# A change to a kernel

A Trainium2 kernel in raw Bass. Each change is traced through the code before it is run; then its result is given, and at the end why.

## The inputs

From the reference program:

~~~python
kernel_name = 'mk_decoder_postln_d1_seqx_r4_ecc4c3'
~~~

The reference program's inputs, by name, type and shape:

~~~text
x: float32 [32, 256, 256]
ctx_1024: float32 [32, 120, 256]
fside_1xSxS2_0: float32 [1, 256, 120]
L0_attn_Wq: float32 [256, 256]
L0_attn_Wk: float32 [16, 256]
L0_attn_Wv: float32 [16, 256]
L0_xattn_W1: float32 [256, 256]
L0_xattn_b1: float32 [256]
L0_xattn_W2: float32 [256, 256]
L0_xattn_b2: float32 [256]
L0_ffn_Wg: float32 [8, 256]
L0_ffn_W1: float32 [8, 1024, 256]
L0_ffn_b1: float32 [8, 1024]
L0_ffn_Wo: float32 [256, 512]
L0_ffn_bo: float32 [256]
~~~

## The kernel

This version passes the check below. Parts that the changes do not touch are left out, as marked.

~~~python
from contextlib import ExitStack
import numpy as np
import concourse.bass as bass
from concourse import mybir
F32 = mybir.dt.float32
BF16 = mybir.dt.bfloat16
F32R = mybir.dt.float32r
U32 = mybir.dt.uint32
ALU = mybir.AluOpType
ACT = mybir.ActivationFunctionType
AX = mybir.AxisListType
P = 128
# ... lines 13 to 17 left out
class Step:
    def __init__(self, j, r):
        self.j, self.r = j, r
    def back(self, k):
        return Step(self.j, self.r - k)
    @property
    def fixed(self):
        return isinstance(self.j, int)
    @property
    def n(self):
        return 4 * self.j + self.r
    @property
    def half(self):
        return 2 * self.j + self.r // 2
    @property
    def s2(self):
        return self.r % 2
# ... lines 35 to 40 stand in the diff
    NH = 16
    DK = D // NH
    DC = D // P
    QC = S // P
    E = io["wg_t"].shape[1]
    UNITS = 16
    SELF_SCALE = DK ** -0.5
    CROSS_SCALE = D ** -0.5
    GROUP = 4 * SC
    NGROUP = B // 4
    STRIDE = dram["stride"]
    def sb(name, shape, dt=F32):
        return ctx.enter_context(nc.sbuf_tensor(name, shape, dt))
    def ps(name, shape, dt=F32):
        return ctx.enter_context(nc.psum_tensor(name, shape, dt))
# ... lines 56 to 62 stand in the diff
    wk = sb("wk", [P, DC, KROWS])
    wv = sb("wv", [P, DC, DK])
    kstack = sb("kstack", [P, 4, S], BF16)
    att = sb("att", [P, 2, QC, D])
    xres = sb("xres", [P, 2, QC, D])
    att_t = sb("att_t", [P, 2, 2 * S])
    vaug = sb("vaug", [P, 4, QC, 32])
# ... lines 70 to 76 stand in the diff
    with (nc.sbuf_tensor("w1", [P, DC, D], F32) as w1, nc.sbuf_tensor("w2t", [P, DC, D], F32) as w2t,
          nc.sbuf_tensor("wc", [P, DC, D], F32) as wc, nc.sbuf_tensor("gram", [P, DC, D], F32) as gram,
          nc.sbuf_tensor("ctx_t", [P, DC, 2, GROUP], F32) as ctx_t):
        pass
    PT = 8
    probs = sb("probs", [P, PT, 2 * S])
    xt = sb("xt", [P, 2, DC, S])
    qpart = sb("qpart", [P, 2, 3, DC, S], BF16)
# ... lines 85 to 125 left out
    x2 = sb("x2", [P, 2, QC, ROW])
# ... lines 127 to 130 left out
    topf = sb("topf", [P, 2, QC, 2])
    gneg = sb("gneg", [P, 2, QC])
    gexp = sb("gexp", [P, 2, QC, E])
# ... lines 134 to 138 left out
    before = sb("before", [P, P], BF16)
    all_ones = sb("all_ones", [P, P], BF16)
    place = sb("place", [P, 2, QC, E])
# ... lines 142 to 144 left out
    PART = 512
    with nc.sbuf_tensor("part_raw", [P, 2, PART], F32) as part_raw:
# ... lines 147 to 168 left out
    sm = {n: sem(n) for n in names}
    def wait(eng, name, value):
        if isinstance(value, int) and value <= 0:
            return
        eng.wait_ge(sm[name], value)
    def done(b, per=1, k=None):
        k = per if k is None else k
        return per * b.n + k
    def active(b):
        return not b.fixed or 0 <= b.n < B
    def clamp(b):
        return Step(0, B - 1) if b.fixed and b.n >= B else b
    def pipeline(eng, step):
        for n in range(B + 7):
            step(Step(0, n))
    def load_context_group(eng, g):
        name = "ctx_group_odd" if g % 2 else "ctx_group_even"
        eng.dma_start(ctx_t[:, :, g % 2, :],
# ... lines 187 to 195 stand in the diff
    def draining(t):
        return t.n > B
    def att_bank(t, g):
        return psS[:, g] if draining(t) else psA
    def context_group(t, u):
        places = [(0, UNITS)] * 2 + [(n, k) for n in (1, 2) for k in (3, 8, 13)]
        return [g for g in range(NGROUP) if t.fixed and (t.n, u) == places[g]]
    def sync(sp):
# ... lines 204 to 219 left out
        def load_experts(t):
# ... lines 221 to 223 left out
            if t.n == B + 1:
                wait(sp, "kv_projected", B)
                wait(sp, "q_stored", 16 * B)
                wait(sp, "q_split", 2 * B)
                wait(sp, "k_split", B)
                load_low(6)
                load_low(7)
            if t.n == B + 3:
                wait(sp, "pv_done", 4 * B)
# ... lines 233 to 236 left out
                wait(sp, "mask_ready", B)
                wait(sp, "y1_ready", B)
                wait(sp, "att_transposed", 2 * B)
                for e in range(E // 2):
                    sp.dma_start(dram["w1_hi"][:, dram["piece"](e)].bitcast(F32), dram["w1_hi_parts"][:, dram["piece"](e)]
                                 ).then_inc(dram["w1_loaded"], 16)
            if t.n == B + 4:
                H2 = dram["b1"].shape[1] // E
                wait(sp, "cross_scored", B)
                sp.dma_start(dram["bo"][:, :], io["bo"].unsqueeze(0).to_broadcast([P, D])
                             ).then_inc(dram["biases_loaded"], 16)
                wait(sp, "score_link", B)
                sp.dma_start(dram["wo_raw"][:, :, :], io["wo_t"].rearrange("(c p) d -> p c d", p=P)
                             ).then_inc(dram["wo_loaded"], 16)
# ... lines 251 to 253 left out
        def load_low(e):
# ... lines 255 to 257 left out
            sp.dma_start(dram["w1_lo"][:, dram["piece"](e)].bitcast(F32), dram["w1_lo_parts"][:, dram["piece"](e)]
                         ).then_inc(dram["w1_loaded"], 16)
# ... lines 260 to 266 left out
        def store_parts(t):
            for k in weight_parts(t.n):
                sp.wait_ge(dram["part_split"], k + 1)
                sp.dma_start(dram["w1_lo_parts"][:, k * PART:(k + 1) * PART], part_lo[:, k % 2].bitcast(F32)
                             ).then_inc(dram[f"lo_stored{k % 2}"], 16)
# ... lines 272 to 277 stand in the diff
                sp.dma_start(xt[:, b.s2], io["x_t"][bass.ds(b.n, 1)].rearrange("o (c p) s -> p (o c) s", p=P)
                             ).then_inc(sm[f"xt_loaded{b.s2}"], 16)
        def step(t):
            load_xt(t)
            load_parts(t)
            if t.fixed and t.n == 0:
                load_setup()
            b = t.back(7)
            if active(b):
                wait(sp, "comb_ready", done(b))
                rows = dram["sum"].rearrange("(b s) d -> b s d", s=S)[bass.ds(b.n, 1)]
                sp.dma_start(rows.rearrange("o (c p) d -> p (o c) d", p=P), x2[:, b.s2, :, 0:D + E]
                             ).then_inc(sm[f"x2_stored{b.s2}"], 16)
            b = t.back(3)
            if active(b):
                wait(sp, "y1_ready", done(b.back(2)))
                sp.dma_start(xres[:, b.s2], io["x"][bass.ds(b.n, 1)].rearrange("o (c p) d -> p (o c) d", p=P)
                             ).then_inc(sm[f"xres_loaded{b.s2}"], 16)
            b = t.back(4)
            if active(b):
                wait(sp, "cross_out", done(b.back(2)))
                sp.dma_start(ctxv[:, b.s2], io["context"][bass.ds(b.n, 1)].rearrange("o k d -> (o k) d")
                             ).then_inc(sm[f"ctxv_loaded{b.s2}"], 16)
            if active(t):
                wait(sp, "q1_cast", done(t))
                wait(sp, "q_split", done(t, 2))
                sp.dma_start(dram["q"][t.s2].rearrange("t (c p) s -> p t c s", p=P), qpart[:, t.s2]
                             ).then_inc(sm["q_stored"], 16)
            b = t.back(2)
            if active(b):
                wait(sp, "m_copied", done(b))
                sp.dma_start(qstack[KROWS:KROWS + MROWS, b.s4], mrows[:, b.s2]).then_inc(sm[f"m_stacked{b.s2}"], 16)
            b = t
            if active(b):
                wait(sp, "q_stored", done(b, 16))
                wait(sp, "scored", done(b.back(4), UNITS))
                for i, part in enumerate(QPART):
                    sp.dma_start(qstack[i * DK:(i + 1) * DK, b.s4],
# ... lines 316 to 321 stand in the diff
    def drained(sp):
        for s in range(2):
            sp.wait_ge(sm[f"x2_stored{s}"], 16 * (B // 2))
            sp.wait_ge(sm[f"dispatched{s}"], 2 * QC * 16 * (B // 2))
    def gpsimd(pool):
        pool.memset(ident[:, :], 0.0).then_inc(sm["pool_chain"], 1)
# ... lines 328 to 330 left out
        pool.memset(all_ones[:, :], 1.0)
        pool.memset(before[:, :], 1.0)
# ... lines 333 to 339 stand in the diff
                  allow_small_or_imprecise_dtypes=True)
        pool.memset(vaug[:, :, :, :], 0.0).then_inc(sm["pool_chain"], 1)
        pool.wait_ge(sm["pool_chain"], 2)
        pool.memset(vaug[:, :, :, DK:DK + 1], 1.0)
        pool.affine_select(out=ident[:, :], in_=ident[:, :], compare_op=ALU.not_equal, fill=1.0, base=0,
                           pattern=[[-1, P]], channel_multiplier=1).then_inc(sm["pool_chain"], 1)
        pool.wait_ge(sm["pool_chain"], 3)
        pool.affine_select(out=before[:, :], in_=before[:, :], compare_op=ALU.is_gt, fill=0.0, base=0,
                           pattern=[[1, P]], channel_multiplier=-1)
# ... lines 349 to 354 stand in the diff
            pool.iota(number[:, :], pattern=[[1, number.shape[1]]], base=0, channel_multiplier=0,
                      allow_small_or_imprecise_dtypes=True)
            pool.memset(upper[:, :, :], 1.0).then_inc(sm["pool_chain"], 1)
# ... lines 358 to 364 stand in the diff
                           ).then_inc(dram["pads_stored"], 16)
            pool.dma_start(dram["lists"][E * STRIDE:E * STRIDE + E * P, :].rearrange("(k p) r -> p k r", p=P),
                           pad[:, E:, :]).then_inc(dram["pads_stored"], 16)
        def rstd(b, var, mv, vare, nmean, out, shift, ready, more=None):
# ... lines 369 to 371 left out
            pool.tensor_tensor(vare[:, b.s2], mv[:, b.s2, :, 1], eps_c[:, :], ALU.add)
            pool.tensor_tensor(nmean[:, b.s2], mv[:, b.s2, :, 0], neg_one[:, :], ALU.mult).then_inc(sm[ready], 1)
# ... lines 374 to 376 left out
            pool.tensor_tensor(shift[:, b.s2], nmean[:, b.s2], out[:, b.s2], ALU.mult).then_inc(sm[ready], 1)
# ... lines 378 to 380 left out
        def dispatch(b, c):
            for k in range(2):
                pool.indirect_dma_start(
                    out=dram["lists"], out_offset=bass.IndirectOffsetOnAxis(
                        ap=slots[:, b.s2, 2 * c + k:2 * c + k + 1], axis=0),
                    in_=x2[:, b.s2, c, :], in_offset=None).then_inc(sm[f"dispatched{b.s2}"], 16)
        def step(t):
            b7, b6, b4 = t.back(7), t.back(6), t.back(4)
            if active(b6) and draining(t):
                power(b6, vare2, rstd2, "rstd2_ready")
            elif active(b6):
                rstd(b6, "var2_ready", mv2, vare2, nmean2, rstd2, shift2, "rstd2_ready")
            if active(t):
                wait(pool, "q_rest", done(t))
                wait(pool, "q_stored", done(t.back(2), 16))
                pool.tensor_tensor(qpart[:, t.s2, 1], qrest[:, t.s2], one_c[:, :].unsqueeze(2).to_broadcast([P, DC, S]),
                                   ALU.mult).then_inc(sm["q_split"], 1)
                wait(pool, "slots_ready", done(b7))
                wait(pool, "q_split", 2 * t.n + 1)
                pool.tensor_tensor(qpart[:, t.s2, 2], qrest[:, t.s2], qpart[:, t.s2, 1], ALU.subtract
                                   ).then_inc(sm["q_split"], 1)
            if t.n == 0:
                expert_constants()
            if active(b7):
                if not active(t):
                    wait(pool, "slots_ready", done(b7))
                dispatch(b7, 0)
            if active(b4):
                wait(pool, "att_normed", done(b4, 2))
                wait(pool, f"xres_loaded{b4.s2}", 16 * b4.half + 16)
                pool.tensor_tensor(y1[:, b4.s2], att[:, b4.s2], xres[:, b4.s2], ALU.add).then_inc(sm["y1_ready"], 1)
            if active(b7):
                dispatch(b7, 1)
            if active(b4):
                if draining(t):
                    power(b4, vare1, rstd1, "rstd1_ready")
                    wait(pool, "score_link", done(b4.back(2)))
                else:
                    rstd(b4, "var1_ready", mv1, vare1, nmean1, rstd1, shift1, "rstd1_ready",
                         ("score_link", done(b4.back(2))))
                if t.fixed and t.n == 4:
                    wait(pool, "setup_loaded", 16 * 6)
                    wait(pool, "bias_copied", NGROUP)
                pool.tensor_tensor(mask_b[:, b4.s2], mask[:, :, :],
                                   keybias[:, bass.ds(b4.n * SC, SC)].unsqueeze(1).to_broadcast([P, QC, SC]), ALU.add
                                   ).then_inc(sm["mask_ready"], 1)
        pipeline(pool, step)
    def tensor(pe):
# ... lines 429 to 485 left out
        def att_transpose(t, g):
            b = t.back(4)
            wait(pe, "att_copied", 2 * b.n + g + 1)
            if draining(t):
                wait(pe, "max_reduced", UNITS * B)
# ... lines 491 to 510 left out
        def step(t):
# ... lines 512 to 627 left out
            if t.n == B + 5:
                keep_busy(80)
        pipeline(pe, step)
    def scalar(act):
        copy = nc.scalar.copy
        act.wait_ge(sm["consts_made"], 1)
        def round_part(k):
# ... lines 635 to 640 stand in the diff
        def copy_projections():
            act.wait_ge(sm["wc_product"], 1)
            for oc in range(DC):
# ... lines 644 to 667 left out
        def step(t):
            b2, b3, b4, b5, b6 = (t.back(k) for k in range(2, 7))
            for u in range(UNITS):
# ... lines 671 to 708 left out
                if u == 10 and active(b5):
                    wait(act, "cprob_transposed", done(b5))
                    wait(act, "cross_out", done(b5.back(2)))
                    copy(cprob_t[:, b5.s2], psB[0:SC, 0:S]).then_inc(sm["cprobt_copied"], 1)
                if u == 11 and active(b6):
                    wait(act, "gate_max", done(b6))
                    wait(act, "comb_ready", done(b6.back(2)))
# ... lines 716 to 721 left out
                if u == 12 and active(t):
# ... lines 723 to 726 left out
                    copy(kstack[0:KROWS, t.s4], psB[0:KROWS, 0:S]).then_inc(sm["kv_cast"], 1)
# ... lines 728 to 747 left out
    def vector(dve):
# ... lines 749 to 751 left out
        def copy_vectors():
            dve.wait_ge(sm["setup_loaded"], 16 * 6)
            dve.wait_ge(sm["c_product"], 1)
            v.tensor_tensor(cvec[:, :], psT[:, 0, 0:DC], b2c[:, :], ALU.add).then_inc(sm["wc_copied"], 1)
# ... lines 756 to 790 left out
        def split_max(b, k):
# ... lines 792 to 798 left out
            if k == 1:
                v.tensor_tensor(r, m, part[:, 0], ALU.subtract).then_inc(sm["m_link"], 1)
            elif k == 2:
                v.tensor_copy(part[:, 1], r).then_inc(sm["m_link"], 1)
            else:
                v.tensor_tensor(part[:, 2], r, part[:, 1], ALU.subtract).then_inc(sm["m_split"], 1)
        def own_rstd(b, mv, vare, out, shift, var, ready, k):
            if k == 0:
                wait(dve, var, done(b))
                v.tensor_scalar(vare[:, b.s2], mv[:, b.s2, :, 1], EPS, None, ALU.add).then_inc(sm[ready], 1)
# ... lines 809 to 858 left out
        def step(t):
            b1, b2, b4, b5, b6, b7 = (t.back(k) for k in (1, 2, 4, 5, 6, 7))
            gate = lambda k: dve.wait_ge(sm["gate_link"], done(b6, 7, k))
            for u in range(UNITS):
# ... lines 863 to 886 left out
                if u == 1 and active(b7):
                    wait(dve, "slot_link", 3 * b7.n + 2)
                    v.tensor_reduce(slotf[:, b7.s2], chosen[:, b7.s2], AX.X, ALU.add).then_inc(sm["slot_link"], 1)
# ... lines 890 to 903 left out
                if u == 4 and active(b5):
# ... lines 905 to 907 left out
                    v.scalar_tensor_tensor(cscore[:, b5.s2], psA[:, 0:QC * SC].rearrange("p (c k) -> p c k", c=QC),
                                           CROSS_SCALE, mask_b[:, b5.s2], ALU.mult, ALU.add).then_inc(sm["score_link"], 1)
# ... lines 910 to 934 left out
                if u == 10 and active(b6):
                    gate(2)
                    v.tensor_copy(topf[:, b6.s2], topi[:, b6.s2, :, 0:2]).then_inc(sm["gate_link"], 1)
# ... lines 938 to 957 left out
                if u == 12 and active(b6):
                    wait(dve, "gate_exp", done(b6))
                    v.scalar_tensor_tensor(gden[:, b6.s2], gsum[:, b6.s2], GATE_EPS, gtop[:, b6.s2, :, 0], ALU.mult,
                                           ALU.add).then_inc(sm["gate_link"], 1)
# ... lines 962 to 984 left out
                if u == 10:
                    for k in weight_parts(t.n):
                        dve.wait_ge(dram["part_rounded"], k + 1)
                        v.tensor_tensor(part_lo[:, k % 2], part_raw[:, k % 2], high_half(k).bitcast(F32), ALU.subtract
                                        ).then_inc(dram["part_split"], 1)
            if t.fixed and t.n == 0:
                copy_vectors()
            for g in context_group(t, UNITS):
                copy_keybias(g)
            if active(b6):
# ... lines 995 to 1005 stand in the diff
                now, then = base[:, b6.s2, :], base[:, 1 - b6.s2, :]
                v.tensor_tensor(place[:, b6.s2], count[:, 0:QC, :], now.unsqueeze(1).to_broadcast([P, QC, E]), ALU.add)
                v.tensor_tensor(then, count[:, QC, :], now, ALU.add).then_inc(sm["slot_link"], 1)
        pipeline(dve, step)
    return {"sync": sync, "drained": drained, "gpsimd": gpsimd, "tensor": tensor, "scalar": scalar, "vector": vector}
def experts(nc, ctx, io, dram):
    base, ident, neg_half, neg_one, eps_c = (dram[k] for k in ("base", "ident", "neg_half", "neg_one", "eps_c"))
    number, listbase, upper = dram["number"], dram["listbase"], dram["upper"]
    T = dram["sum"].shape[0]
    D = io["x"].shape[2]
    E, _, H2 = io["f1_t"].shape
# ... lines 1017 to 1023 stand in the diff
    PAIRS = T // (QC * P)
    def sb(name, shape, dt=F32):
        return ctx.enter_context(nc.sbuf_tensor(name, shape, dt))
# ... lines 1027 to 1039 stand in the diff
    below = sb("below", [P, E, E])
    upto = sb("upto", [P, E])
# ... lines 1042 to 1060 stand in the diff
    mv = sb("mv3", [P, 4, QC, 2])
    vare = sb("vare3", [P, 4, QC])
    rstd = sb("rstd3", [P, 4, QC])
    nmean = sb("nmean3", [P, 4, QC])
    shift = sb("shift3", [P, 4, QC])
    psX = ps("psX", [P, 2, 512])
    psHa = ps("psHa", [P, 2, 512])
# ... lines 1068 to 1081 stand in the diff
    def wait(eng, name, value):
        if isinstance(value, int) and value <= 0:
            return
        eng.wait_ge(sm[name], value)
# ... lines 1086 to 1102 stand in the diff
        with eng.Fori(2, PAIRS // 4) as j:
            for r in range(4):
# ... lines 1105 to 1111 stand in the diff
        eng.wait_ge(dram["pads_stored"], 32)
        eng.wait_ge(sm["pads_placed"], 1)
        for e in lists:
            row = eng.value_load(pad_tab[0:1, e:e + 1], min_val=0, max_val=(E - 1) * STRIDE + T)
            eng.dma_start(dram["lists"][bass.ds(row, P), :], dram["pad_rows"][e * P:(e + 1) * P, :]
                          ).then_inc(sm["pads_written"], 16)
    def sync(sp, drained):
        copy_pads(sp, range(0, E // 2))
        drained(sp)
        sp.wait_ge(sm["tables_ready"], 2)
# ... lines 1122 to 1130 stand in the diff
            wait(sp, "y_ready", done(t.back(4), QC))
# ... lines 1132 to 1138 stand in the diff
            load_x2(Step(0, n))
        for s in range(4):
            sp.wait_ge(sm[f"g_stored{s}"], 16 * ((TILES - s + 3) // 4))
        def pair_step(t):
            if active(t, PAIRS):
                load_rows(t)
                if not t.fixed or t.n >= 4:
                    load_x2(t)
        pair_pipeline(sp, pair_step)
# ... lines 1148 to 1172 stand in the diff
                wait(pool, "normed", done(b.back(4)))
                pool.tensor_tensor(vare[:, b.s4], mv[:, b.s4, :, 1], eps_c[:, :], ALU.add)
                pool.tensor_tensor(nmean[:, b.s4], mv[:, b.s4, :, 0], neg_one[:, :], ALU.mult
# ... lines 1176 to 1179 left out
                pool.tensor_tensor(shift[:, b.s4], nmean[:, b.s4], rstd[:, b.s4], ALU.mult
                                   ).then_inc(sm["rstd3_ready"], 1)
        pair_pipeline(pool, pair_step)
    def tensor(pe):
        mm = nc.tensor.matmul
        pe.wait_ge(sm["tables_ready"], 2)
        pe.wait_ge(dram["w1_loaded"], 16 * (E + E // 2))
# ... lines 1187 to 1195 left out
        def expert(w, e, first):
            return lambda k: w[:, bass.ds(e * (DC * H2) + (k * H2 + first), H)]
        def load_expert(i):
            return pe.value_load(exp_tab[0:1, bass.ds(i.n, 1)], min_val=0, max_val=E - 1)
        ahead = []
        def step(t):
            i = t.back(1)
# ... lines 1203 to 1212 stand in the diff
                wait(pe, "xet_rounded", done(i))
                wait(pe, "hb_ready", done(i.back(2)))
                product(psHb[:, i.s2, :], xet_hi[:, i.s2], xet_lo[:, i.s2], expert(w1_hi, e, H), expert(w1_lo, e, H), DC,
                        lambda: wait(pe, "xet_split", done(i))).then_inc(sm["b_product"], 1)
# ... lines 1217 to 1223 stand in the diff
            if isinstance(m, int) and m == 0:
                pe.wait_ge(dram["wo_split"], 1)
            wait(pe, "gt_rounded", m + 1)
            wait(pe, "y_ready", m - 1)
            product(psY[:, c, 0:D], gt_hi[:, c], gt_lo[:, c], lambda k: wo_hi[:, k], lambda k: wo_lo[:, k], HC,
                    lambda: wait(pe, "gt_split", m + 1)).then_inc(sm["y_product"], 1)
        def pair_step(t):
# ... lines 1231 to 1241 stand in the diff
                if c == 1 and active(t, PAIRS):
                    combine(QC * t.n, t, 0)
        pair_pipeline(pe, pair_step)
    def scalar(act):
        copy = nc.scalar.copy
        copy_pads(act, range(E // 2, E))
        act.wait_ge(dram["wo_loaded"], 16)
        copy(wo_hi[:, :, :], wo_raw[:, :, :]).then_inc(dram["wo_rounded"], 1)
        def step(t):
            if active(t):
                wait(act, "x_transposed", done(t))
                wait(act, "a_product", done(t.back(2)))
                copy(xet_hi[:, t.s2], psX[:, t.s2, 0:D]).then_inc(sm["xet_rounded"], 1)
            i = t.back(1)
            if active(i):
                wait(act, "hb_ready", done(i))
                wait(act, "g_ready", done(i.back(2)))
                nc.scalar.activation(sig[:, i.s2], hb[:, i.s2], ACT.Sigmoid).then_inc(sm["sig_ready"], 1)
        pipeline(act, step)
        def pair_step(t):
            for c in range(QC):
                if active(t, PAIRS):
                    wait(act, "g_transposed", QC * t.n + c + 1)
                    wait(act, "y_product", QC * t.n + c - 1)
                    copy(gt_hi[:, c], psG[:, c]).then_inc(sm["gt_rounded"], 1)
            b = t.back(3)
            if active(b, PAIRS):
                wait(act, "rstd3_ready", 3 * b.n + 3)
                wait(act, f"result_stored{b.s4}", ring(b))
# ... lines 1271 to 1278 left out
        for s in range(4):
            act.wait_ge(sm[f"result_stored{s}"], 16 * (PAIRS // 4))
    def vector(dve):
        v = nc.vector
        links = 0
        def link(ins):
            nonlocal links
            links += 1
            ins.then_inc(sm["table_link"], 1)
            dve.wait_ge(sm["table_link"], links)
        last = base[:, 0, :]
        v.tensor_copy(pad_tab[:, :], last).then_inc(sm["pads_placed"], 1)
# ... lines 1291 to 1295 left out
        v.tensor_scalar(skip[:, :], ntile[:, :], -float(P), float(STRIDE), ALU.mult, ALU.add)
        link(v.tensor_reduce(upto[:, :], below[:, :, :], AX.X, ALU.add))
        link(v.tensor_tensor(past[:, :, :], number[:, :].unsqueeze(2).to_broadcast([P, TILES, E]),
                             upto[:, :].unsqueeze(1).to_broadcast([P, TILES, E]), ALU.is_ge))
        link(v.tensor_tensor(past_skip[:, :, :], past[:, :, :], skip[:, :].unsqueeze(1).to_broadcast([P, TILES, E]),
                             ALU.mult))
        link(v.tensor_reduce(rowf[:, :], past_skip[:, :, :], AX.X, ALU.add))
        link(v.scalar_tensor_tensor(rowf[:, :], number[:, :], float(P), rowf[:, :], ALU.mult, ALU.add))
# ... lines 1304 to 1309 stand in the diff
        dve.wait_ge(sm["tables_ready"], 2)
        dve.wait_ge(dram["wo_split"], 1)
        dve.wait_ge(dram["biases_loaded"], 16 * (1 + E))
        def step(t):
            x, i = t, t.back(1)
            if active(x):
                wait(dve, "xet_rounded", done(x))
                v.tensor_tensor(xet_lo[:, x.s2], psX[:, x.s2, 0:D], xet_hi[:, x.s2].bitcast(F32), ALU.subtract
                                ).then_inc(sm["xet_split"], 1)
            if active(i):
                e = dve.value_load(exp_tab[0:1, bass.ds(i.n, 1)], min_val=0, max_val=E - 1)
                wait(dve, "b_product", done(i))
# ... lines 1322 to 1337 stand in the diff
            wait(dve, "gt_rounded", QC * t.n + c + 1)
            v.tensor_tensor(gt_lo[:, c], psG[:, c], gt_hi[:, c].bitcast(F32), ALU.subtract
                            ).then_inc(sm["gt_split"], 1)
        def finish(b, c):
            wait(dve, "y_product", QC * b.n + c + 1)
            if c == 0:
                wait(dve, "normed", done(b.back(4)))
                wait(dve, "x2_biased", done(b))
            v.tensor_tensor(y[:, b.s4, c, :], psY[:, c, 0:D], x2in[:, b.s4, c, 0:D], ALU.add).then_inc(sm["y_ready"], 1)
        def pair_step(t):
            b, q = t.back(1), t.back(2)
            if active(t, PAIRS):
                wait(dve, f"x2_loaded{t.s4}", ring(t) + 16)
                v.tensor_reduce(csum[:, t.s2], x2in[:, t.s4, :, D:D + E], AX.X, ALU.add).then_inc(sm["csum_ready"], 1)
# ... lines 1352 to 1356 left out
            if active(t, PAIRS):
                wait(dve, "csum_ready", done(t))
# ... lines 1359 to 1361 left out
                last.then_inc(sm["x2_biased"], 1)
# ... lines 1363 to 1366 left out
            if active(b, PAIRS):
                wait(dve, "y_ready", QC * b.n + QC)
# ... lines 1369 to 1376 left out
def decoder_layer(nc, io, out):
    B, S, D = io["x"].shape
    E = io["wg_t"].shape[1]
    H2 = io["f1_b"].shape[1]
    T = B * S
    stride = T + P
    with ExitStack() as ctx:
# ... lines 1384 to 1392 stand in the diff
            "out": out,
            "semaphores": ctx,
            "w1_piece": D // P * H2,
            "piece": lambda e: slice(e * (D // P) * H2, (e + 1) * (D // P) * H2),
        }
        DC, H, QC, W1 = D // P, H2 // 2, 2, E * (D // P) * H2
        for name, shape in (("base", [P, 2, E]), ("ident", [P, P]), ("neg_half", [P, QC]), ("neg_one", [P, QC]),
                            ("eps_c", [P, QC]), ("number", [P, 2 * T // P + E - 1]), ("listbase", [P, E]), ("upper", [P, E, E])):
# ... lines 1401 to 1407 stand in the diff
                dram[name] = late.enter_context(nc.sbuf_tensor(name, shape, dt))
            place("b1", [P, E * H2])
            place("bo", [P, D])
# ... lines 1411 to 1419 stand in the diff
            first = attention(nc, early, io, dram)
        block = ctx.enter_context(nc.Block())
        @block.sync
        def _(sp):
            first["sync"](sp)
            second["sync"](sp, first["drained"])
# ... lines 1426 to 1441 left out
def kernel(**inputs):
# ... lines 1443 to 1445 left out
    D = a["x"].shape[2]
# ... lines 1447 to 1467 left out
    for name, array in laid.items():
        array = np.ascontiguousarray(array)
        arrays[f"in_{name}"] = array
        io[name] = nc.dram_tensor(f"in_{name}", array.shape, mybir.dt.from_np(array.dtype), kind="ExternalInput").ap()
    out = nc.dram_tensor("out", a["x"].shape, F32, kind="ExternalOutput").ap()
    decoder_layer(nc, io, out)
    result = run_bass_kernel_spmd(nc, [arrays], core_ids=[0])
    return result.results[0]["out"]
~~~

## The check

Each version is built for the chip and then run in the instruction-level simulator with its race detector on. The run must end, and the outputs must be finite and agree with the reference within bounds. A version can fail by a data race, a semaphore race, a deadlock, NaN or inf, wrong values, a read of memory that it has not written, or a refusal by the build. The simulator fills memory that was never written with NaN and refuses most reads of bytes that still belong to an earlier tile.

## Change 1, to the kernel above

~~~diff
--- before.py
+++ after.py
@@ -35,6 +35,15 @@
     @property
     def s4(self):
         return self.r % 4
+class Tile(Step):
+    @property
+    def n(self):
+        return 8 * self.j + self.r
+    @property
+    def s8(self):
+        return self.r % 8
+    def back(self, k):
+        return Tile(self.j, self.r - k)
 def attention(nc, ctx, io, dram):
     B, S, D = io["x"].shape
     SC = io["context"].shape[1]
@@ -56,7 +65,7 @@
     def sem(name):
         return dram["semaphores"].enter_context(nc.semaphore(name))
     base, ident, neg_half, neg_one, eps_c = (dram[k] for k in ("base", "ident", "neg_half", "neg_one", "eps_c"))
-    ROW = D + E + 2
+    ROW = D + E + 1
     keymap = sb("keymap", [P, DC, B * SC])
     keybias = sb("keybias", [P, B * SC])
     wq = sb("wq", [P, DC, D])
@@ -70,7 +79,8 @@
     ksmall = sb("ksmall", [P, 2, S], BF16)
     uvec_all = sb("uvec_all", [P, DC, P])
     rden = sb("rden", [P, 2, QC * 8])
-    with nc.sbuf_tensor("pad", [P, 2 * E, ROW], F32) as pad:
+    ZROWS = 4
+    with nc.sbuf_tensor("pad", [P, 2 * E, ROW], F32) as pad, nc.sbuf_tensor("zeros", [P, dram["g_rows"].shape[1]], F32) as zeros:
         pass
     sb("w1_hi_high", [P, dram["w1_piece"] * E // 2])
     qstack = sb("qstack", [P, 4, NH, S], BF16)
@@ -187,9 +197,10 @@
                       io["context_t"][:, g * GROUP:(g + 1) * GROUP].rearrange("(c p) k -> p c k", p=P)
                       ).then_inc(sm[name], 16)
     def weight_parts(n):
-        if n in (1, 17):
-            return range(n - 1, n + 1)
-        return range(n, n + 1) if 2 <= n < 16 or 18 <= n < 32 else range(0)
+        if n in (3, 4, 5, 19, 20, 21):
+            first = 2 * (n % 16 - 3) + n // 16 * 16
+            return range(first, first + 2)
+        return range(n, n + 1) if 6 <= n < 16 or 22 <= n < 32 else range(0)
     def high_half(k):
         first = dram["w1_piece"] * E // 2 + k % 16 * PART
         return dram["w1_hi"][:, first:first + PART]
@@ -272,6 +283,15 @@
                 if k < 16:
                     sp.dma_start(dram["w1_hi_parts"][:, k * PART:(k + 1) * PART], high_half(k).bitcast(F32)
                                  ).then_inc(dram[f"hi_stored{k % 2}"], 16)
+        def clear_rows(t):
+            places = dram["g_rows"].rearrange("(p k) h -> p k h", p=P)
+            pieces = places.shape[1] // ZROWS
+            if t.n == 0:
+                sp.wait_ge(dram["zeros_made"], 1)
+            for n in range(t.n * pieces // 3, (t.n + 1) * pieces // 3) if t.n < 3 else ():
+                sp.dma_start(places[:, n * ZROWS:(n + 1) * ZROWS, :],
+                             zeros[:, :].unsqueeze(1).to_broadcast([P, ZROWS, zeros.shape[1]])
+                             ).then_inc(dram["rows_cleared"], 16)
         def load_xt(b):
             if active(b):
                 wait(sp, "kv_projected", done(b.back(2)))
@@ -316,6 +336,7 @@
                                  dram["q"][b.s2, part].rearrange("(h d) s -> d h s", d=DK)
                                  ).then_inc(sm[f"q_stacked{b.s2}"], 16)
             store_parts(t)
+            clear_rows(t)
             if t.fixed:
                 load_experts(t)
         pipeline(sp, step)
@@ -333,7 +354,7 @@
         pool.iota(base[:, 0, :], pattern=[[STRIDE, E]], base=0, channel_multiplier=0,
                   allow_small_or_imprecise_dtypes=True)
         for s in range(2):
-            pool.iota(x2[:, s, :, D + E], pattern=[[2 * P, QC]], base=2 * s * S, channel_multiplier=2,
+            pool.iota(x2[:, s, :, D + E], pattern=[[P, QC]], base=s * S, channel_multiplier=1,
                       allow_small_or_imprecise_dtypes=True)
         pool.memset(one_c[:, :], 1.0)
         pool.iota(iota_e[:, :, :], pattern=[[0, QC], [1, E]], base=0, channel_multiplier=0,
@@ -349,6 +370,7 @@
         pool.tensor_copy(ident_b[:, :], ident[:, :]).then_inc(sm["consts_made"], 1)
         def expert_constants():
             number, listbase, upper = dram["number"], dram["listbase"], dram["upper"]
+            pool.memset(zeros[:, :], 0.0).then_inc(dram["zeros_made"], 1)
             pool.memset(pad[:, :, :], 0.0).then_inc(sm["pool_chain"], 1)
             pool.iota(listbase[:, :], pattern=[[STRIDE, E]], base=0, channel_multiplier=0,
                       allow_small_or_imprecise_dtypes=True)
@@ -358,7 +380,7 @@
             pool.wait_ge(sm["pool_chain"], 5)
             pool.affine_select(out=upper[:, :, :], in_=upper[:, :, :], compare_op=ALU.is_ge, fill=0.0, base=0,
                                pattern=[[1, E], [-1, E]], channel_multiplier=0)
-            pool.iota(pad[:, :, D + E], pattern=[[2 * P, 2 * E]], base=2 * B * S, channel_multiplier=2,
+            pool.iota(pad[:, :, D + E], pattern=[[P, 2 * E]], base=B * S, channel_multiplier=1,
                       allow_small_or_imprecise_dtypes=True).then_inc(sm["pool_chain"], 1)
             pool.wait_ge(sm["pool_chain"], 6)
             pool.dma_start(dram["pad_rows"].rearrange("(k p) r -> p k r", p=P), pad[:, 0:E, :]
@@ -635,6 +657,7 @@
             act.wait_ge(dram[f"part_loaded{k % 2}"], 16 * (k // 2 + 1))
             if k == 0:
                 act.wait_ge(dram["pads_stored"], 32)
+                act.wait_ge(dram["rows_cleared"], 16 * (dram["g_rows"].shape[0] // (P * ZROWS)))
             if k >= 16:
                 act.wait_ge(dram[f"hi_stored{k % 2}"], 16 * ((k - 16) // 2 + 1))
             copy(high_half(k), part_raw[:, k % 2]).then_inc(dram["part_rounded"], 1)
@@ -995,11 +1018,11 @@
                 gate(7)
                 wait(dve, "hot_ready", done(b6))
                 for c in range(QC):
-                    v.scalar_tensor_tensor(x2[:, b6.s2, c, D:D + E], gexp[:, b6.s2, c, :],
+                    last = v.scalar_tensor_tensor(x2[:, b6.s2, c, D:D + E], gexp[:, b6.s2, c, :],
                                                   gden[:, b6.s2, c:c + 1], hotsum[:, b6.s2, c, :], ALU.mult, ALU.mult)
-                v.tensor_copy(x2[:, b6.s2, :, D + E + 1], topf[:, b6.s2, :, 0]).then_inc(sm["comb_ready"], 1)
+                last.then_inc(sm["comb_ready"], 1)
                 if not b6.fixed or b6.n >= 2:
-                    v.tensor_scalar(x2[:, b6.s2, :, D + E], x2[:, b6.s2, :, D + E], float(4 * S), None, ALU.add)
+                    v.tensor_scalar(x2[:, b6.s2, :, D + E], x2[:, b6.s2, :, D + E], float(2 * S), None, ALU.add)
                 wait(dve, "counted", done(b6))
                 wait(dve, "slot_link", 3 * b6.n - 2)
                 count = psB[:, 0:3 * E].rearrange("p (c e) -> p c e", e=E)
@@ -1017,7 +1040,7 @@
     H = H2 // 2
     DC, HC = D // P, H // P
     ROW = dram["lists"].shape[1]
-    ID, FIRST = D + E, D + E + 1
+    ID = D + E
     STRIDE = dram["stride"]
     TILES = 2 * T // P + E - 1
     QC = 2
@@ -1027,13 +1050,12 @@
     def ps(name, shape, dt=F32):
         return ctx.enter_context(nc.psum_tensor(name, shape, dt))
     I32 = mybir.dt.int32
-    rows, row_sum, x2in, y, result = (dram[k] for k in ("rows", "row_sum", "x2in", "y", "result"))
+    rows, x2in, y, result = (dram[k] for k in ("rows", "x2in", "y", "result"))
     w1_hi, w1_lo, b1, bo = dram["w1_hi"], dram["w1_lo"], dram["b1"], dram["bo"]
     wo_hi = sb("wo_hi", [P, HC, D], F32R)
     wo_lo = sb("wo_lo", [P, HC, D], F32R)
     with nc.sbuf_tensor("wo_raw", [P, HC, D], F32) as wo_raw:
         dram["wo_raw"] = wo_raw
-    g = sb("g", [P, 4, H])
     cnt = sb("cnt", [P, E])
     cnti = sb("cnti", [P, E], I32)
     ntile = sb("ntile", [P, E])
@@ -1042,19 +1064,24 @@
     skip = sb("skip", [P, E])
     with (nc.sbuf_tensor("gt_hi", [P, 2, HC * P], F32R) as gt_hi, nc.sbuf_tensor("gt_lo", [P, 2, HC * P], F32R) as gt_lo):
         pass
+    with nc.sbuf_tensor("g", [P, 4, H], F32) as g:
+        pass
     past = sb("past", [P, TILES, E])
     past_skip = sb("past_skip", [P, TILES, E])
     rowf = sb("rowf", [P, TILES])
     expf = sb("expf", [P, TILES])
     row_tab = sb("row_tab", [P, TILES], I32)
     exp_tab = sb("exp_tab", [P, TILES], I32)
+    turn = sb("turn", [P, TILES])
+    turn_tab = sb("turn_tab", [P, TILES], I32)
     pad_tab = sb("pad_tab", [P, E], I32)
-    xe = sb("xe", [P, 4, ROW])
+    xe = sb("xe", [P, 8, ROW])
     hb = sb("hb", [P, 2, H])
     sig = sb("sig", [P, 2, H])
     xet_hi = sb("xet_hi", [P, 2, DC * P], F32R)
     xet_lo = sb("xet_lo", [P, 2, DC * P], F32R)
-    away = sb("away", [P, 4])
+    place = sb("place2", [P, 4])
+    zero = sb("zero", [P, 1])
     slot = sb("slot", [P, 4], U32)
     csum = sb("csum2", [P, 2, QC])
     stats = sb("stats3", [P, 4, QC, 6])
@@ -1068,14 +1095,15 @@
     psHb = ps("psHb", [P, 2, 512])
     psG = psHa
     psY = psHb
-    names = ["pads_written", "table_link", "tables_ready", "pads_placed",
+    names = ["pads_written", "table_link", "tables_ready", "turns_ready", "zero_ready", "pads_placed",
              "xe_loaded0", "xe_loaded1", "xe_loaded2", "xe_loaded3",
+             "xe_loaded4", "xe_loaded5", "xe_loaded6", "xe_loaded7",
              "x_transposed", "b_product", "a_product",
-             "xet_rounded", "xet_split", "sig_ready", "away_ready",
+             "xet_rounded", "xet_split", "sig_ready", "place_ready",
              "hb_ready", "ha_ready", "g_ready", "g_stored0", "g_stored1", "g_stored2", "g_stored3",
              "rows_loaded0", "rows_loaded1", "rows_loaded2", "rows_loaded3",
              "x2_loaded0", "x2_loaded1", "x2_loaded2", "x2_loaded3",
-             "rows_added", "g_transposed", "gt_rounded", "gt_split", "y_product", "csum_ready", "x2_biased", "y_ready",
+             "g_transposed", "gt_rounded", "gt_split", "y_product", "csum_ready", "x2_biased", "y_ready",
              "stats3_ready", "var3_ready", "rstd3_ready", "normed",
              "result_stored0", "result_stored1", "result_stored2", "result_stored3"]
     sm = {n: dram["semaphores"].enter_context(nc.semaphore(n)) for n in names}
@@ -1086,17 +1114,19 @@
     def done(i, per=1):
         return per * (i.n + 1)
     def ring(i):
-        return 16 * (i.j + i.r // 4)
+        return 16 * ((2 if isinstance(i, Tile) else 1) * i.j + i.r // 4)
+    def ring8(i):
+        return 16 * (i.j + i.r // 8)
     def active(i, count=TILES):
         return not i.fixed or 0 <= i.n < count
     def pipeline(eng, step):
-        for r in range(8):
-            step(Step(0, r))
-        with eng.Fori(2, TILES // 4) as j:
-            for r in range(4):
-                step(Step(j, r))
-        for r in range(TILES % 4 + 3):
-            step(Step(TILES // 4, r))
+        for r in range(16):
+            step(Tile(0, r))
+        with eng.Fori(2, TILES // 8) as j:
+            for r in range(8):
+                step(Tile(j, r))
+        for r in range(TILES % 8 + 3):
+            step(Tile(TILES // 8, r))
     def pair_pipeline(eng, step):
         for r in range(8):
             step(Step(0, r))
@@ -1105,7 +1135,7 @@
                 step(Step(j, r))
         for r in range(4):
             step(Step(PAIRS // 4, r))
-    stored_rows = dram["g_rows"][0:2 * T, :].rearrange("(b p c k) h -> b p c (k h)", p=P, c=QC, k=2)
+    stored_rows = dram["g_rows"][0:T, :].rearrange("(b p c) h -> b p c h", p=P, c=QC)
     x2_rows = dram["sum"].rearrange("(b p c) d -> b p c d", p=P, c=QC)
     out = dram["out"].rearrange("b s d -> (b s) d").rearrange("(b p c) d -> b p c d", p=P, c=QC)
     def copy_pads(eng, lists):
@@ -1122,9 +1152,9 @@
         sp.wait_ge(sm["pads_written"], 16 * E)
         def step(t):
             if active(t):
-                wait(sp, "g_ready", done(t.back(4)))
+                wait(sp, "g_ready", done(t.back(8)))
                 row = sp.value_load(row_tab[0:1, bass.ds(t.n, 1)], min_val=0, max_val=E * STRIDE + (E - 1) * P)
-                sp.dma_start(xe[:, t.s4], dram["lists"][bass.ds(row, P), :]).then_inc(sm[f"xe_loaded{t.s4}"], 16)
+                sp.dma_start(xe[:, t.s8], dram["lists"][bass.ds(row, P), :]).then_inc(sm[f"xe_loaded{t.s8}"], 16)
         pipeline(sp, step)
         sp.wait_ge(sm["a_product"], TILES)
         def load_x2(t):
@@ -1132,7 +1162,7 @@
             sp.dma_start(x2in[:, t.s4], x2_rows[bass.ds(t.n, 1)].rearrange("o p c d -> (o p) c d")
                          ).then_inc(sm[f"x2_loaded{t.s4}"], 16)
         def load_rows(t):
-            wait(sp, "rows_added", done(t.back(4), QC))
+            wait(sp, "g_transposed", done(t.back(4), QC))
             sp.dma_start(rows[:, t.s4], stored_rows[bass.ds(t.n, 1)].rearrange("o p c h -> (o p) c h")
                          ).then_inc(sm[f"rows_loaded{t.s4}"], 16)
         for n in range(4):
@@ -1148,25 +1178,32 @@
     def gpsimd(pool):
         def step(t):
             o = t.back(2)
+            turn = None
+            for m in range(1, 4):
+                before = o.back(m)
+                if active(o) and (not o.fixed or o.n >= 8):
+                    turn = pool.value_load(turn_tab[0:1, bass.ds(o.n, 1)], min_val=0, max_val=16) if turn is None else turn
+                    wait(pool, f"g_stored{before.s4}", ring(before) + turn)
+                elif active(o) and before.n >= 0:
+                    wait(pool, f"g_stored{before.s4}", ring(before) + 16)
+            if active(o):
+                wait(pool, "g_ready", done(o))
             if active(t):
-                wait(pool, f"xe_loaded{t.s4}", ring(t) + 16)
-                wait(pool, "g_ready", done(o))
-                pool.tensor_tensor(away[:, t.s4:t.s4 + 1], xe[:, t.s4, FIRST:FIRST + 1],
-                                   expf[:, bass.ds(t.n, 1)], ALU.subtract).then_inc(sm["away_ready"], 1)
+                wait(pool, f"xe_loaded{t.s8}", ring8(t) + 16)
+                pool.tensor_tensor(place[:, t.s4:t.s4 + 1], xe[:, t.s8, ID:ID + 1], zero[:, :], ALU.add
+                                   ).then_inc(sm["place_ready"], 1)
+            elif active(o):
+                pool.tensor_tensor(place[:, o.s4:o.s4 + 1], xe[:, o.s8, ID:ID + 1], zero[:, :], ALU.add)
             if active(o):
-                if not active(t):
-                    wait(pool, "g_ready", done(o))
                 pool.indirect_dma_start(out=dram["g_rows"], out_offset=bass.IndirectOffsetOnAxis(
-                    ap=slot[:, o.s4:o.s4 + 1], axis=0), in_=g[:, o.s4], in_offset=None
+                    ap=slot[:, o.s4:o.s4 + 1], axis=0), in_=g[:, o.s4], in_offset=None, compute_op=ALU.add
                     ).then_inc(sm[f"g_stored{o.s4}"], 16)
+        pool.wait_ge(dram["rows_cleared"], 16 * (dram["g_rows"].shape[0] // (P * 4)))
+        pool.wait_ge(sm["turns_ready"], 1)
+        pool.memset(zero[:, :], 0.0).then_inc(sm["zero_ready"], 1)
+        pool.wait_ge(sm["zero_ready"], 1)
         pipeline(pool, step)
         def pair_step(t):
-            if active(t, PAIRS):
-                wait(pool, f"rows_loaded{t.s4}", ring(t) + 16)
-                for c in range(QC):
-                    wait(pool, "g_transposed", QC * t.n + c - 3)
-                    pool.tensor_tensor(row_sum[:, t.s2 * QC + c], rows[:, t.s4, c, 0:H], rows[:, t.s4, c, H:2 * H], ALU.add
-                                       ).then_inc(sm["rows_added"], 1)
             b = t.back(3)
             if active(b, PAIRS):
                 wait(pool, "var3_ready", done(b))
@@ -1203,10 +1240,10 @@
             if active(i):
                 e = ahead.pop() if ahead else load_expert(i)
             if active(t):
-                wait(pe, f"xe_loaded{t.s4}", ring(t) + 16)
+                wait(pe, f"xe_loaded{t.s8}", ring8(t) + 16)
                 wait(pe, "xet_split", done(t.back(2)))
                 for k in range(DC):
-                    last = nc.tensor.transpose(psX[:, t.s2, k * P:(k + 1) * P], xe[:, t.s4, k * P:(k + 1) * P],
+                    last = nc.tensor.transpose(psX[:, t.s2, k * P:(k + 1) * P], xe[:, t.s8, k * P:(k + 1) * P],
                                                ident[:, :])
                 last.then_inc(sm["x_transposed"], 1)
             if active(i):
@@ -1217,7 +1254,7 @@
                 wait(pe, "ha_ready", done(i.back(2)))
                 product(psHa[:, i.s2, :], xet_hi[:, i.s2], xet_lo[:, i.s2], expert(w1_hi, e, 0), expert(w1_lo, e, 0), DC,
                         lambda: None).then_inc(sm["a_product"], 1)
-            if active(i) and active(t) and t.r % 4 != 3:
+            if active(i) and active(t) and t.r % 8 != 7:
                 ahead.append(load_expert(t))
         pipeline(pe, step)
         def combine(m, s, c):
@@ -1231,11 +1268,12 @@
             b = t.back(1)
             for c in range(QC):
                 if active(t, PAIRS):
-                    wait(pe, "rows_added", QC * t.n + c + 1)
+                    if c == 0:
+                        wait(pe, f"rows_loaded{t.s4}", ring(t) + 16)
                     wait(pe, "gt_split", QC * t.n + c - 1)
                     for k in range(HC):
                         last = nc.tensor.transpose(psG[:, c, k * P:(k + 1) * P],
-                                                   row_sum[:, t.s2 * QC + c, k * P:(k + 1) * P], ident[:, :])
+                                                   rows[:, t.s4, c, k * P:(k + 1) * P], ident[:, :])
                     last.then_inc(sm["g_transposed"], 1)
                 if c == 0 and active(b, PAIRS):
                     combine(QC * t.n - 1, b, 1)
@@ -1304,6 +1342,8 @@
         v.tensor_scalar(row_tab[:, :], rowf[:, :], float(E * STRIDE + (E - 1) * P), None, ALU.min).then_inc(sm["tables_ready"], 1)
         link(v.tensor_reduce(expf[:, :], past[:, :, :], AX.X, ALU.add))
         v.tensor_scalar(exp_tab[:, :], expf[:, :], float(E - 1), None, ALU.min).then_inc(sm["tables_ready"], 1)
+        link(v.tensor_tensor(turn[:, 1:TILES], expf[:, 1:TILES], expf[:, 0:TILES - 1], ALU.not_equal))
+        v.tensor_scalar(turn_tab[:, 1:TILES], turn[:, 1:TILES], 16.0, None, ALU.mult).then_inc(sm["turns_ready"], 1)
         dve.wait_ge(dram["wo_rounded"], 1)
         v.tensor_tensor(wo_lo[:, :, :], wo_raw[:, :, :], wo_hi[:, :, :].bitcast(F32), ALU.subtract
                         ).then_inc(dram["wo_split"], 1)
@@ -1322,16 +1362,15 @@
                 wait(dve, "sig_ready", done(i.back(2)))
                 v.tensor_tensor(hb[:, i.s2], psHb[:, i.s2, :], b1[:, bass.ds(e * H2 + H, H)], ALU.add
                                 ).then_inc(sm["hb_ready"], 1)
-                wait(dve, "away_ready", done(i))
+                wait(dve, "place_ready", done(i))
                 wait(dve, f"g_stored{i.s4}", ring(i))
-                v.scalar_tensor_tensor(slot[:, i.s4:i.s4 + 1], away[:, i.s4:i.s4 + 1], 0.0, xe[:, i.s4, ID:ID + 1],
-                                       ALU.not_equal, ALU.add)
+                v.tensor_copy(slot[:, i.s4:i.s4 + 1], place[:, i.s4:i.s4 + 1])
                 wait(dve, "a_product", done(i))
                 v.tensor_tensor(g[:, i.s4], psHa[:, i.s2, :], b1[:, bass.ds(e * H2, H)], ALU.add
                                 ).then_inc(sm["ha_ready"], 1)
                 wait(dve, "ha_ready", done(i))
                 wait(dve, "sig_ready", done(i))
-                v.scalar_tensor_tensor(g[:, i.s4], g[:, i.s4], xe[:, i.s4, bass.ds(e + D, 1)], sig[:, i.s2], ALU.mult,
+                v.scalar_tensor_tensor(g[:, i.s4], g[:, i.s4], xe[:, i.s8, bass.ds(e + D, 1)], sig[:, i.s2], ALU.mult,
                                        ALU.mult).then_inc(sm["g_ready"], 1)
         pipeline(dve, step)
         def split_rows(t, c):
@@ -1384,9 +1423,9 @@
         dram = {
             "q": nc.dram_tensor("q_parts", (2, 3, D, S), BF16, kind="Internal").ap(),
             "sum": nc.dram_tensor("sums", (T, D + E), F32, kind="Internal").ap(),
-            "g_rows": nc.dram_tensor("g_rows", (2 * (T + 2 * E * P), H2 // 2), F32, kind="Internal").ap(),
-            "lists": nc.dram_tensor("lists", (E * (stride + P), D + E + 2), F32, kind="Internal").ap(),
-            "pad_rows": nc.dram_tensor("pad_rows", (E * P, D + E + 2), F32, kind="Internal").ap(),
+            "g_rows": nc.dram_tensor("g_rows", (T + 2 * E * P, H2 // 2), F32, kind="Internal").ap(),
+            "lists": nc.dram_tensor("lists", (E * (stride + P), D + E + 1), F32, kind="Internal").ap(),
+            "pad_rows": nc.dram_tensor("pad_rows", (E * P, D + E + 1), F32, kind="Internal").ap(),
             "w1_lo_parts": nc.dram_tensor("w1_lo_parts", (P, E * (D // P) * H2), F32, kind="Internal").ap(),
             "w1_hi_parts": nc.dram_tensor("w1_hi_parts", (P, E // 2 * (D // P) * H2), F32, kind="Internal").ap(),
             "stride": stride,
@@ -1401,7 +1440,7 @@
             dram[name] = ctx.enter_context(nc.sbuf_tensor(name, shape, F32))
         for name in ("biases_loaded", "part_loaded0", "part_loaded1", "part_rounded", "part_split", "lo_stored0",
                      "lo_stored1", "hi_stored0", "hi_stored1",
-                     "w1_loaded", "wo_loaded", "wo_rounded", "wo_split", "pads_stored"):
+                     "w1_loaded", "wo_loaded", "wo_rounded", "wo_split", "pads_stored", "zeros_made", "rows_cleared"):
             dram[name] = ctx.enter_context(nc.semaphore(name))
         with ExitStack() as late:
             def place(name, shape, dt=F32):
@@ -1411,9 +1450,9 @@
             with nc.sbuf_tensor("result", [P, 4, QC, D], F32) as result:
                 dram["result"] = result
             place("w1_hi", [P, W1], F32R)
-            with (nc.sbuf_tensor("rows", [P, 4, QC, 2 * H], F32) as rows, nc.sbuf_tensor("row_sum", [P, 4, H], F32) as row_sum,
+            with (nc.sbuf_tensor("rows", [P, 4, QC, H], F32) as rows,
                   nc.sbuf_tensor("x2in", [P, 4, QC, D + E], F32) as x2in, nc.sbuf_tensor("y", [P, 4, QC, D], F32) as y):
-                dram.update(rows=rows, row_sum=row_sum, x2in=x2in, y=y)
+                dram.update(rows=rows, x2in=x2in, y=y)
             place("w1_lo", [P, W1], F32R)
             second = experts(nc, late, io, dram)
         with ExitStack() as early:
~~~

### Trace

1. The hunks in order.
- `Tile` adds n = 8j + r and `s8`.
- `ROW` drops to D+E+1, which touches x2, pad, lists and pad_rows.
- `zeros` is allocated beside `pad`, under `w1_hi_high`.
- `weight_parts` now starts at step 3.
- `clear_rows` adds DMAs from zeros into g_rows on `rows_cleared`.
- The id iotas lose their factor 2, and a memset of `zeros` that increments `zeros_made` is added.
- Act waits on `rows_cleared` at part 0.
- `comb_ready` moves to the last gate product, and the id step becomes 2S.
- Experts: FIRST and row_sum go, and `g` leaves its place after `wo_raw` for one in front of `past`. `turn`, `turn_tab`, `place`, `zero` and an eight-deep `xe` are added.
- The tile pipeline unrolls by 8. Stores become accumulating with turn waits. `rows` feeds the transposes directly. DRAM shapes and late tensors shrink.

2. Sizes. `load_low(7)`, `vaug` of width 32 holding DK+1, and 16 parts of 512 over `w1_piece * E // 2` fit D=256, E=8, H=512, H2=1024. With S=256 and B=32, T=8192 and TILES = 128+7 = 135.

3. Clearing. Does it cover g_rows? The rows are 8192+2048 = 10240, so k=80 and pieces=20. Steps 0, 1, 2 issue 6, 7 and 7 DMAs, 20 in all, and both waits ask for 16*20 = 320. Each destination is distinct, and the stride-0 dimension is only in the source. `zeros` is written by the pool memset that increments `zeros_made`, and sp waits for it at t.n == 0. In pool step 0 `expert_constants` comes after the q_split work, which needs q_rest. Sp's `clear_rows` comes last in step 0, after its loads are issued, so no cycle appears in the printed lines.

4. Reuse of zeros by w1_hi. pad is 16*265*4 = 16960 bytes plus 2048 for zeros, 19008 against the 32768 of `w1_hi_high`. The first writer of that half, `copy(high_half(0), ...)`, waits for pads_stored 32 and rows_cleared 320. That is satisfied without act's part 0, since sp issues all clears by step 2 and part 0 comes at step 3.
Counts of weight_parts: n=3,4,5 give 0..5, 6..15 follow; 19,20,21 give 16..21, 22..31 follow. Every k appears once, in order.

5. Ids. x2 id = s*S + c*P + p, plus 2S at each reuse of the slot, gives b*256 + c*128 + p, which is the token row. Pads start at B*S = 8192 and run to 10239, inside the table. `stored_rows` over T rows, as (b p c), matches `x2_rows`. This is consistent.

6. Accumulating stores. The Trainium skill (DMA: Bandwidth & Descriptors) says that an accumulate loses updates beside another access of the same bytes, and that indices in one DMA must be unique. Within one tile, all rows belong to one expert, so tokens are distinct, and pad ids are distinct. Across experts: at o=1, before.n=0 is waited at ring+16 = 16. In a middle trip, o=20 with a changed expert, turn=16; before=19,18,17 have ring 64 and are waited at 80, their full completion. Tile 16 was waited by dve with `g_stored{i.s4}` >= ring(20)=80 before g_ready. With turn=0, tile 19 has the same expert, and an expert change at an earlier tile was already waited for in pool order. Unused tiles get expf=8, which is a change too. The accumulate ordering holds.

7. Loop ends. 16 fixed steps, Fori 2..15 by eight, then 135%8+3 = 10 steps, n=128..137. o=134 is reached at t=136. ring(Tile) = 16*(2j + r//4), and back past zero gives r//4 = -1, which is right. xe slot t.s8 is reloaded after g_ready of t-8. `place` slot t.s4 is rewritten after g_ready of t-2, so dve has read the value of t-4. No fault here.

8. `g` in its new place. It shares bytes with gt_hi/gt_lo (8192 bytes) and with past/past_skip (2*135*8*4 = 8640 bytes). dve writes g after the tables are done. gt_hi is written only after sp has waited for all g_stored, loaded rows and PE has transposed. That reuse is ordered.

9. What now lies where `g` lay? The code reads:
`with nc.sbuf_tensor("wo_raw", [P, HC, D], F32) as wo_raw:`
`dram["wo_raw"] = wo_raw`
and then directly `cnt = sb("cnt", [P, E])`. The scope is closed before the next allocation, the same device by which pad lies under w1_hi_high. wo_raw has 4*256*4 = 4096 bytes. Formerly `g`, 8192 bytes, covered all of it, and dve first wrote g after `dve.wait_ge(dram["wo_split"], 1)`. Now cnt, cnti, ntile (32 bytes each), below (256), upto and skip (32 each) lie over its first 416 bytes or so, and past follows over most of the rest.

10. When is wo_raw live? sp loads it at t.n == B+4 with `wo_loaded`. Act, after `copy_pads`, waits `wo_loaded` 16 and runs `copy(wo_hi[:, :, :], wo_raw[:, :, :])`. dve reads it in `v.tensor_tensor(wo_lo..., wo_raw..., wo_hi..., ALU.subtract)` after `wo_rounded`.
dve's table code comes earlier in its own stream: pads_placed, then below, skip, upto, past and the others, up to turn_tab. Only then comes `dve.wait_ge(dram["wo_rounded"], 1)`. Act's copy_pads waits for `pads_placed`, issued in front of the tables, which orders act after that point and not before the table writes. So act's read of wo_raw and dve's write of skip or past on the same bytes are unordered. Lines 1291 to 1295 are left out, but the printed writes of skip, upto and past are followed by the `wo_rounded` wait and reread anyway.

11. Is there an escape? If act ran first, dve would still subtract wo_hi from a wo_raw holding table data, giving a wrong wo_lo. If the weight DMA landed late, it would overwrite the tables; no printed dve line waits for wo_loaded before them. No schedule is good.

12. Remaining places. rows+x2in+y = 16384+8448+8192 = 33024 bytes, under w1_lo's 65536. The transposes read rows after `rows_loaded`, and rows are reloaded after g_transposed of t-4. turn column 0 is never read, since o.n >= 8. fp32 accumulate on the GpSimd queue is legal.

13. Weighing. The accumulating stores look well ordered. The displaced `g` leaves the table tensors over the live wo_raw, with dve writes unordered against act's read. The race detector should report that before any output is compared; wrong values would be the secondary result. The forecast is a data race.

Verdict before the run: it fails with a data race (chance of passing: 6 in 100).

### Result

The version failed with a data race.

~~~text
RaceCondition: Single-core race (core 0)
WRITE(cnt) without proper synchronization with prior op WRITE(wo_raw) that updates wo_loaded to 16, but this WRITE only waited on wo_loaded >= 0. The prior op is SDMA packets on HWDGE queue of SP (qSPDynamicHW) engines 0,1,2,3,4,5,6,7,8,9,10,11,12,13,14,15 (#511 on engine 0).
Prior Instruction I-920 :  SP DMACopy wait:S[score_link]>=32 out=[dt.float32@wo_raw_set:[[1024, 128], [256, 4], [1, 256]]] in=[dt.float32@in_wo_t_set:[[256, 128], [32768, 4], [1, 256]]] queue=qSPDynamicHW mode=Copy oob_is_err=True cce_op=AluOpType.bypass single_packet=False ant_dge_precooked=True  update:S[wo_loaded]+=16
Current Instruction I-19483 : DVE TensorTensor out=[dt.float32@cnt_set:[[8, 128], [1, 8]]] in=[dt.float32@base_set:[[16, 128], [1, 8]], dt.float32@listbase_set:[[8, 128], [1, 8]]] op=AluOpType.subtract  update:S[table_link]++1
~~~

## Trying a fix

Steps 9 and 10 found it: I-19483 writes cnt over bytes that DMA I-920 fills as wo_raw. Returning g restores the cover. Putting hb and sig over past pays its 8192 bytes; overlaying turn and turn_tab keeps the early table addresses. The zero write gets a wait.

~~~diff
--- before.py
+++ after.py
@@ -1057,4 +1057,5 @@
     with nc.sbuf_tensor("wo_raw", [P, HC, D], F32) as wo_raw:
         dram["wo_raw"] = wo_raw
+    g = sb("g", [P, 4, H])
     cnt = sb("cnt", [P, E])
     cnti = sb("cnti", [P, E], I32)
@@ -1065,18 +1066,18 @@
     with (nc.sbuf_tensor("gt_hi", [P, 2, HC * P], F32R) as gt_hi, nc.sbuf_tensor("gt_lo", [P, 2, HC * P], F32R) as gt_lo):
         pass
-    with nc.sbuf_tensor("g", [P, 4, H], F32) as g:
+    with nc.sbuf_tensor("hb", [P, 2, H], F32) as hb, nc.sbuf_tensor("sig", [P, 2, H], F32) as sig:
+        pass
+    with nc.sbuf_tensor("turn", [P, TILES], F32) as turn:
         pass
     past = sb("past", [P, TILES, E])
     past_skip = sb("past_skip", [P, TILES, E])
-    rowf = sb("rowf", [P, TILES])
+    with nc.sbuf_tensor("rowf", [P, TILES], F32) as rowf:
+        pass
+    turn_tab = sb("turn_tab", [P, TILES], I32)
     expf = sb("expf", [P, TILES])
     row_tab = sb("row_tab", [P, TILES], I32)
     exp_tab = sb("exp_tab", [P, TILES], I32)
-    turn = sb("turn", [P, TILES])
-    turn_tab = sb("turn_tab", [P, TILES], I32)
     pad_tab = sb("pad_tab", [P, E], I32)
     xe = sb("xe", [P, 8, ROW])
-    hb = sb("hb", [P, 2, H])
-    sig = sb("sig", [P, 2, H])
     xet_hi = sb("xet_hi", [P, 2, DC * P], F32R)
     xet_lo = sb("xet_lo", [P, 2, DC * P], F32R)
@@ -1201,4 +1202,5 @@
         pool.wait_ge(dram["rows_cleared"], 16 * (dram["g_rows"].shape[0] // (P * 4)))
         pool.wait_ge(sm["turns_ready"], 1)
+        pool.wait_ge(sm["xe_loaded0"], 16)
         pool.memset(zero[:, :], 0.0).then_inc(sm["zero_ready"], 1)
         pool.wait_ge(sm["zero_ready"], 1)
~~~

The first write of g waits for wo_split, so wo_raw is dead by then. past, turn and rowf are dead before hb, sig and turn_tab replace them, and all stores finish before gt_hi and gt_lo are written. The space total does not grow. Left-out attention tensors under the moved late tensors remain a risk, as does the detector's view of the accumulating stores, which the first fault may have hidden. The balance favours a pass. Chance of passing: 75 in 100.

The patched version failed with a data race.

~~~text
RaceCondition: Single-core race (core 0)
WRITE(zero) without proper synchronization with prior op READ(before) which is PE instruction #3602, but this WRITE is only synchronized with PE instructions through #3522.
Prior Instruction I-9641 :  PE Matmult out=[dt.float32@psS_set:[[1024, 128], [1, 128]]] in=[dt.bfloat16@before_set:[[128, 128], [1, 128]], dt.bfloat16@all_ones_set:[[128, 128], [1, 128]]] start_tensor_calc=True stop_tensor_calc=True tile_size=(128, 128) tile_position=(0, 0) 
Current Instruction I-2807 :  PL Memset wait:S[xe_loaded0]>=16 out=[dt.float32@zero_set:[[1, 128], [1, 1]]] mode=Const constant=0  update:S[zero_ready]++1
~~~

### A second try, on top of the first

The first fault is gone; the race on cnt no longer shows. The first patch fell short elsewhere: its wait for xe_loaded0 orders the memset of zero after the stores and the tables, but not after the last PE reads. The message puts I-2807, the Pool write of zero, over before, which PE instruction #3602 reads in a Matmult, while Pool is ordered only through #3522. The gap is 80, so the reader is likely the last matmul of keep_busy(80) at t.n == B + 5, whose body is left out. No consumer orders it for Pool. This repair supplies a PE completion later in PE order. The transposes of tile 0 give one in x_transposed, and they already wait for xe_loaded0. The same wait precedes the first write of place2, the neighbour of zero.

~~~diff
--- before.py
+++ after.py
@@ -1202,5 +1202,5 @@
         pool.wait_ge(dram["rows_cleared"], 16 * (dram["g_rows"].shape[0] // (P * 4)))
         pool.wait_ge(sm["turns_ready"], 1)
-        pool.wait_ge(sm["xe_loaded0"], 16)
+        pool.wait_ge(sm["x_transposed"], 1)
         pool.memset(zero[:, :], 0.0).then_inc(sm["zero_ready"], 1)
         pool.wait_ge(sm["zero_ready"], 1)
~~~

Tile 0's transposes come after every attention matmul in PE order, so their increment covers #3602 and, through xe_loaded0, all that the old wait covered. They need nothing from Pool's tile loop, so no cycle appears in the printed lines. Later increments of x_transposed follow the first on PE, so they race with nothing. Another late tensor over a left-out one, or a fault in the accumulating stores, may still show; a pass is more likely. Chance of passing: 77 in 100.

The patched version passed the check.

The run confirms the restored cover of `wo_raw` and the order behind `zero`; the patched version was not run on a chip. It cures both faults, but gives up the new place of `g`, and Pool's first tile now waits for tile 0's transposes. Naming `keep_busy(80)` guessed at left-out lines. Whether the change alone raced on `before` is not shown, since the first patch moved `zero`. The overlays of `turn` and `turn_tab` were not tested alone.

## Why change 1 failed

By code and message, `cnt` took bytes of `wo_raw`, and nothing orders its write with the DMA that fills them. Such a write must come after that DMA's completion and the last read of its data, or before the DMA starts; the order may run through other semaphores. Before the change, `g` covered them behind `dve.wait_ge(dram["wo_split"], 1)`.

The run of the first patch shows a second case: a write over reused bytes must be ordered behind their last reader, here by the completion of that matmul or of a later matmul or transpose on PE. The waits for loads and tables did not reach that matmul.

A chip could be harmed: table data may replace weights that the subtraction rereads, or a late load may corrupt the tables (not run).

The trace in hindsight. Step 9 decided it: `cnt` follows the closed scope of `wo_raw`. Step 10 added the missing order. It led with act's read, while the message names the load's write, the case step 11 mentions.

Two statements are false, and one is only loose.
- Step 3: "Sp's `clear_rows` comes last in step 0" is only loose. The call `load_experts(t)` follows it in the code, but issues nothing in step 0; part of its body is left out.
- Step 11: "No schedule is good". A load landing after the last table step but before act's copy leaves the weights and the finished tables intact, overwriting only intermediates already used; the order permits it.
- Step 9: "past follows over most of the rest". `past` has 135*8*4 = 4320 bytes and the rest is 4096-416 = 3680, so it covers all of it.

The sizes in step 2 were inferred; the first message confirms B=32, E=8, D=256 and HC=4. The trace compared late tensors with each other and with DMA loads, but did not ask what attention tensor lies under the new `zero`. The first try named that risk and gave `zero` a wait; its run showed that the wait did not reach far enough. The pass of the patched version settles the doubts on clearing, ids and accumulating stores for the simulator only.

To carry over. When a tensor is moved or removed behind a scope that closes at once, find which tensor now takes the freed bytes, and compare its first write with the last use of the old tensor, including the DMA that fills it. Do the same for every tensor that the repair shifts.
